# A change to a kernel

A Trainium2 kernel in raw Bass. Each change is traced through the code before it is run; then its result is given, and at the end why.

## The inputs

From the reference program:

~~~python
kernel_name = 'mk_macaron_d1_jaxref_r8_c119d0'
~~~

The reference program's inputs, by name, type and shape:

~~~text
L0_attn_hidden_states: float32 [4, 512, 256]
L0_attn_wq_a: float32 [256, 64]
L0_attn_q_a_norm_w: float32 [64]
L0_attn_wq_b: float32 [64, 2048]
L0_attn_wkv_a: float32 [256, 128]
L0_attn_kv_a_norm_w: float32 [64]
L0_attn_wkv_b: float32 [64, 2048]
L0_attn_wo: float32 [1024, 256]
L0_ffn_gate_kernel: float32 [256, 8]
L0_ffn_w0_kernel: float32 [8, 256, 512]
L0_ffn_w1_kernel: float32 [8, 256, 512]
L0_ffn_wo_kernel: float32 [8, 512, 256]
~~~

## The kernel

This version passes the check below. Parts that the changes do not touch are left out, as marked.

~~~python
import math
from contextlib import ExitStack
import numpy as np
import concourse.bass as bass
from concourse import mybir
F32 = mybir.dt.float32
F32R = mybir.dt.float32r
I32 = mybir.dt.int32
U32 = mybir.dt.uint32
ALU = mybir.AluOpType
ACT = mybir.ActivationFunctionType
AX = mybir.AxisListType
P = 128
B, S, D = 4, 512, 256
T = B * S
NT = T // P
GT = S // P
# ... lines 18 to 20 left out
E, TOPK, MLP = 8, 2, 512
MC = MLP // P
REGION = T + P
TILES = (T * TOPK + E * (P - 1)) // P
SPARE = TILES - T * TOPK // P
# ... lines 26 to 29 left out
NH, HD, ROPE = 16, 64, 64
HALF = ROPE // 2
PAIRS = NH // 2
SCALE = (HD + ROPE) ** -0.5
NPAIR = B * PAIRS
LN_EPS, RMS_EPS = 1e-5, 1e-6
F32_SHARED = 13 * S + P
PT_WORDS = 10 * GT * P
F32R_SHARED = 8 * S + PT_WORDS + B * GT * HD + 4 * 3 * P
BY_ACT, BY_DVE = (2, 3, 6), (0, 1, 4, 5, 7)
AHEAD = 3
def rope_tables():
    base, factor, fast, slow, orig, mscale = 10000.0, 40.0, 32.0, 1.0, 512, 0.707
    ex = np.arange(0, ROPE, 2, dtype=np.float64) / ROPE
    extra, inter = 1.0 / base ** ex, 1.0 / (factor * base ** ex)
    corr = lambda rot: ROPE * math.log(orig / (rot * 2 * math.pi)) / (2 * math.log(base))
    low, high = max(math.floor(corr(fast)), 0), min(math.ceil(corr(slow)), ROPE - 1)
    if low == high:
        high = high + 0.001
    ramp = np.clip((np.arange(HALF, dtype=np.float64) - low) / (high - low), 0.0, 1.0)
    freq = inter * ramp + extra * (1.0 - ramp)
    ang = np.outer(np.arange(S, dtype=np.float64), freq)
    m = (0.1 * mscale * math.log(factor) + 1.0) / 1.0
    return (np.cos(ang) * m).astype(np.float32), (np.sin(ang) * m).astype(np.float32)
# ... lines 54 to 60 left out
C_KSIN = C_KCOS + GT * HALF
C_COS = C_KSIN + GT * HALF
C_SIN = C_COS + S
C_ALL = C_SIN + S
def constants():
    c = np.zeros((P, C_ALL), np.float32)
    c[:, C_ID:C_ID + P] = np.eye(P)
    c[:, C_UP:C_UP + P] = np.triu(np.ones((P, P)), 1)
    c[:, C_ONE:C_ONE + P] = 1.0
    c[:, C_IOTA:C_IOTA + E] = np.arange(E)
    c[:, C_BASE:C_BASE + E] = np.arange(E) * REGION
    c[:, C_J:C_J + TILES] = np.arange(TILES)
    c[:, C_STEP:C_STEP + NT] = np.arange(NT) * P
    c[:, C_HALF:C_HALF + NT] = -0.5
    cos, sin = rope_tables()
# ... lines 76 to 82 stand in the diff
    def __init__(self, eng, sem):
        self.eng, self.sem, self.done = eng, sem, 0
    def step(self, ins):
        ins.then_inc(self.sem, 1)
        self.done += 1
    def settle(self):
        self.eng.wait_ge(self.sem, self.done)
def build(nc, x_in, wq_a, qn_w, wq_b, wkv_a, kvn_w, wkv_b, wo, gate, w0, w1, wout, const, ids_in, out):
    xs = nc.dram_tensor("rows_by_expert", [E * REGION + SPARE * P, ROW], F32, kind="Internal").ap()
    xd = nc.dram_tensor("x_after_moe", [T, D], F32, kind="Internal").ap()
    invd = nc.dram_tensor("inverse_sums", [NPAIR, 2 * S], F32, kind="Internal").ap()
    atd = nc.dram_tensor("attended_transposed", [B * PAIRS * P, S], F32, kind="Internal").ap()
    ctx = ExitStack()
    with ctx:
        def sb(name, shape, dt=F32):
            return ctx.enter_context(nc.sbuf_tensor(name, shape, dt))
        def sem(name):
            return ctx.enter_context(nc.semaphore(name))
        def sems(name, n):
            return [sem(f"{name}{k}") for k in range(n)]
        bank = [ctx.enter_context(nc.psum_tensor(f"bank{k}", [P, 512], F32)) for k in range(8)]
        wraw = sb("expert_weights", [P, 2, WEXP])
        whi = sb("expert_weights_high", [P, 2 * WEXP], F32R)
        wlo_at = -(-nc.sbuf_base // 32) * 32
        wlo = sb("expert_weights_low", [P, 2 * WEXP], F32R)
        wlo_plain = nc.alloc_sbuf_tensor_at("expert_weights_low_plain", [P, 2 * WEXP], F32, offset=wlo_at)
        parts = sb("split_rows_and_inner", [P, 2 * (3 * D + MLP)], F32R)
        cst = sb("constants", [P, C_ALL])
        ids = sb("token_ids", [P, NT], I32)
        gate_sb = sb("gate_weights", [P, KC, E])
        wproj = sb("attention_in_weights", [P, KC, 3 * HD])
        norm_w = sb("latent_norm_weights", [P, 2])
        rows = [sb(f"rows{u}", [P, GT, TOPK, ROW]) for u in range(2)]
        wpair = sb("query_weights", [P, PAIRS, 3, P])
        rows.append(wpair[:, :, :, :].rearrange("p a s n -> p (a s n)")[:, 0:GT * TOPK * ROW]
                    .rearrange("p (t k n) -> p t k n", t=GT, k=TOPK))
        wvo = sb("value_out_weights", [P, PAIRS, D])
        zrow = sb("empty_rows", [P, ROW])
# ... lines 121 to 127 stand in the diff
            n = int(np.prod(shape))
            v = small[:, used[0]:used[0] + n]
            used[0] += n
            assert used[0] <= 1160
            if dt != F32:
                v = v.bitcast(dt)
            names = "abcd"[:len(shape)]
            return v.rearrange(f"p ({' '.join(names)}) -> p {' '.join(names)}", **dict(zip(names, shape)))
        def area(at, shape, parts=P):
            n = int(np.prod(shape))
            v = shared[0:parts, at:at + n]
            names = "abcd"[:len(shape)]
            return v.rearrange(f"p ({' '.join(names)}) -> p {' '.join(names)}", **dict(zip(names, shape)))
        def split_area(t, at, shape):
            n = int(np.prod(shape))
            names = "abcd"[:len(shape)]
            return t[:, at:at + n].rearrange(f"p ({' '.join(names)}) -> p {' '.join(names)}", **dict(zip(names, shape)))
# ... lines 145 to 150 left out
        qcos, qsin = cst[:, C_COS:C_SIN], cst[:, C_SIN:C_ALL]
# ... lines 152 to 194 left out
        xall = area(0, [NT, D])
        o = NT * D
        stage_q = area(o, [NH * 2 * HD])
        stage_kv = area(o + 2048, [NH * 2 * HD], HD)
        stage_o = area(o + 4096, [NH, D], HD)
        qnT = area(o + 8192, [NH, HD], HD)
        knT = area(o + 9216, [NH, HD], HD)
        vT = area(o + 10240, [NH, HD], HD)
        o = 2 * GT * D
        ge_tab = area(o, [TILES, E])
        o = 2 * GT * D
        xslot = [area(o + k * ROW, [ROW]) for k in range(3)]
        o += 3 * ROW + 2
        gated = area(o, [MLP])
        inter = area(o + MLP, [MLP])
        ysb = [area(o + 2 * MLP + k * D, [D]) for k in range(3)]
        kEh, kOh, cq = (split_area(whi, k * B * S, [B, S]) for k in range(3))
        kEl, kOl = (split_area(wlo, k * B * S, [B, S]) for k in range(2))
        prob = [area(k * S, [S]) for k in range(4)]
# ... lines 214 to 219 stand in the diff
        o += 8 * S
        pT = area(F32_SHARED + o, [10, GT, P])
        o += PT_WORDS
        values = area(F32_SHARED + o, [B, GT, HD])
        o += B * GT * HD
        wch, wcl = ([split_area(split, o + (2 * k + par) * 3 * P, [3, P]) for par in range(2)] for k in range(2))
        xTh, xTl = (split_area(parts, k * 3 * D, [3, KC, P]) for k in range(2))
        interTh, interTl = (split_area(parts, 6 * D + k * MLP, [MC, P]) for k in range(2))
# ... lines 228 to 230 left out
        xnT = late[:, m:m + KC * S].rearrange("p (c n) -> p c n", c=KC)
        psq = late[:, m:m + GT * 3 * HD].rearrange("p (t a n) -> p t a n", t=GT, a=3)
        m += KC * S
# ... lines 234 to 237 left out
        rt = [late[:, m + k * GT * HALF:m + (k + 1) * GT * HALF].rearrange("p (t n) -> p t n", t=GT) for k in range(4)]
        attl = [late[:, 0:PAIRS * S].rearrange("p (a n) -> p a n", a=PAIRS), area(F32_SHARED, [PAIRS, S])]
        x2group = [wlo_plain[:, 2 * B * S + k * GT * D:2 * B * S + (k + 1) * GT * D].rearrange("p (a n) -> p a n", a=GT)
                   for k in range(2)]
        xTr = [wvo[:, 0:KC * S // D, :].rearrange("p a n -> p (a n)").rearrange("p (c n) -> p c n", c=KC),
               area(F32_SHARED + PAIRS * S, [KC, S])]
        const_in, x_in_sem = sem("const_in"), sems("x_group_in", NG)
        attw_in, xd_copied = sem("attw_in"), sem("xd_copied")
        zrow_ready = sem("zrow_ready")
        own_v, own_a, own_p = sem("own_v"), sem("own_a"), sem("own_p")
        veps_ready, rstd_ready = sems("veps_ready", 3), sems("rstd_ready", 3)
        xn_ready, xn_psum = sems("xn_ready", 3), sems("xn_psum", 3)
        xn_sb0, xn_sb1 = sems("xn_sb_a", 3), sems("xn_sb_b", 3)
        xn_copied = sems("xn_copied", 2)
        logits_psum, diff_ready, e2_ready = sems("logits_psum", 2), sems("diff_ready", 2), sems("e2_ready", 2)
        mask_ready, ranks_psum = sems("mask_ready", 2), sems("ranks_psum", 2)
        slots_ready = sems("slots_ready", 2)
        scattered = [sems(f"scattered{f}_", 3) for f in range(2)]
        carry_ready, counts_psum, tables_ready, tails_zeroed = sems("carry_ready", 2), sems("counts_psum", 2), sems("tables_ready", 2), sems("tails_zeroed", 2)
        slots_in = [sems(f"slots_in{f}_", 3) for f in range(2)]
        w_in, whi_ready, wlo_ready = sems("expert_in", 2), sems("expert_high", 2), sems("expert_low", 2)
        outer_low_ready = sems("expert_outer_low", 2)
        xth_sb, ith_sb = sems("xt_high_sb", 2), sems("it_high_sb", 2)
        xt_psum, xt_sb = sems("xt_psum", 2), sems("xt_sb", 2)
        h0_psum, h1_psum = sems("h0_psum", 2), sems("h1_psum", 2)
        silu_ready, inter_ready = sems("silu_ready", 2), sems("inter_ready", 2)
# ... lines 264 to 278 stand in the diff
        pT_psum, pT_by_act, pT_by_dve = sem("pT_psum"), sem("pT_by_act"), sem("pT_by_dve")
        o_psum, raw_sb, squares_sb = sem("o_psum"), sem("raw_sb"), sem("squares_sb")
        pinv_ready, invT_psum, invT_sb, inv_stored = sem("pinv_ready"), sem("invT_psum"), sem("invT_sb"), sem("inv_stored")
        inv_in = sems("inv_in", 2)
        att_ready, att_stored = sem("att_ready"), sems("att_stored", 2)
        attl_in = sems("attl_in", 2)
        wo_psum, x2_ready, out_stored = sem("wo_psum"), sem("x2_ready"), sems("out_stored", 2)
        block = ctx.enter_context(nc.Block())
# ... lines 287 to 295 left out
        def among(p, *these):
            return isinstance(p, int) and p in these
        def tile(k):
            return k % 2, k // 2
        def query_bank(p, part):
            return bank[(7, 6, 3)[part]] if among(p, 0) else bank[7]
# ... lines 302 to 313 left out
        def _(sp):
# ... lines 315 to 328 left out
            def load_expert(f, e):
                to = wraw[:, bass.ds(e % 2, 1), :].rearrange("p a n -> p (a n)")
                for at, w, chunks, n in ((0, w0, KC, MLP), (KC * MLP, w1, KC, MLP), (2 * KC * MLP, wout, MC, D)):
                    sp.dma_start(to[:, at:at + chunks * n].rearrange("p (c n) -> p c n", c=chunks),
# ... lines 333 to 337 left out
            for k in range(SPARE):
                at = E * REGION + k * P
                sp.dma_start(xs[at:at + P, :], zrow[:, :]).then_inc(tails_zeroed[0], 16)
            def moe(f):
                sp.wait_ge(tables_ready[f], 1)
                for e in range(E // 2 if f else E):
                    n = sp.value_load(cnt_i[0:1, e:e + 1], min_val=0, max_val=T)
# ... lines 345 to 349 left out
                def load_rows(t, v, again):
                    at = sp.value_load(row_tab[0:1, bass.ds(t, 1)], min_val=0, max_val=E * REGION + (SPARE - 1) * P)
                    if again:
                        sp.wait_ge(tag_sb[f], t - 2)
                    sp.dma_start(xslot[v], xs[bass.ds(at, P), :]).then_inc(slots_in[f][v], 16)
# ... lines 355 to 373 left out
                for v in range(3):
                    sp.wait_ge(added[f][v], 16 * TILES // 3)
            moe(0)
            def load_prep(g):
                if g > 1:
                    sp.wait_ge(xn_psum[1], 2 * (g - 2) + 2)
                sp.dma_start(xprep[g % 2], xd[g * S:(g + 1) * S, :]
                             .rearrange("(t p) d -> p t d", p=P)).then_inc(x_in_sem[g % 2], 16)
# ... lines 382 to 387 stand in the diff
                sp.wait_ge(inv_stored, (p + 1) * 16)
                for hh in range(2):
                    sp.dma_start(inv[par][hh * HD:(hh + 1) * HD], invd[p:p + 1, hh * S:(hh + 1) * S].to_broadcast([HD, S])).then_inc(inv_in[par], 16)
            first = xd[0:S, :].rearrange("(t p) d -> p t d", p=P)
            for k in range(2):
# ... lines 393 to 404 stand in the diff
                    sp.wait_ge(xn_ready[2], (g - 1) * GT // GN[1])
                sp.dma_start(x2group[g % 2], xd[g * S:(g + 1) * S, :]
                             .rearrange("(t p) d -> p t d", p=P)).then_inc(x_in_sem[g % 2], 16)
            def load_attended(g):
                if g > 1:
                    sp.wait_ge(wo_psum, (g - 1) * GT)
                for v in range(2):
                    sp.wait_ge(att_stored[v], 16 * (g + 1) * PAIRS // 2)
                sp.dma_start(attl[g % 2], atd[g * PAIRS * P:(g + 1) * PAIRS * P, :]
# ... lines 414 to 417 left out
            for p in (NPAIR - 4, NPAIR - 3):
                store(p, p % 2)
                spread(p + 2, p % 2)
            sp.wait_ge(o_psum, NPAIR)
            load_attended(1)
            for p in (NPAIR - 2, NPAIR - 1):
                store(p, p % 2)
            for g in range(NG):
# ... lines 426 to 430 left out
                elif g + 2 == NG:
# ... lines 432 to 438 left out
        def _(pool):
            nc.gpsimd.memset(zrow[:, 0:D + 1], 0.0).then_inc(zrow_ready, 1)
            nc.gpsimd.memset(zrow[:, D + 1:ROW].bitcast(I32), SKIP).then_inc(zrow_ready, 1)
            def root(n, at, count):
                nc.gpsimd.tensor_tensor(rstd[:, bass.ds(at, count)], veps[:, bass.ds(at, count)],
# ... lines 444 to 453 left out
            def add_results(f, dst):
                def outer_low(e):
                    par = e % 2
                    pool.wait_ge(whi_ready[f], e * 3 + 3)
                    nc.gpsimd.tensor_tensor(wlo[:, bass.ds(par * WEXP + 2 * WPIECE, WPIECE)],
                                            wraw[:, bass.ds(par, 1), 2 * WPIECE:3 * WPIECE].rearrange("p a n -> p (a n)"),
                                            whi[:, bass.ds(par * WEXP + 2 * WPIECE, WPIECE)].bitcast(F32),
                                            ALU.subtract).then_inc(outer_low_ready[f], 1)
                pool.wait_ge(tables_ready[f], 2)
                for t in range(TILES):
                    v = t % 3
                    if t + 1 < TILES:
                        e = pool.value_load(split_tab[0:1, t + 1:t + 2], min_val=0, max_val=E - 1)
# ... lines 467 to 473 stand in the diff
                        compute_op=ALU.add).then_inc(added[f][v], 16)
                    if t + 1 < TILES:
                        with pool.If(e > 0):
                            outer_low(e)
            pool.wait_ge(const_in, 48)
            for g in range(NG):
                pool.wait_ge(veps_ready[0], g + 1)
                root(0, g * GT, GT)
            for g in range(NG):
                scatter(0, g)
# ... lines 484 to 496 stand in the diff
                pool.wait_ge(ropeB_sb, p + 1)
                nc.gpsimd.tensor_tensor(rope, ropeA, ropeB, ALU.add).then_inc(rope_ready, 1)
            def rope_lower(p, par):
                for hh in range(1 if among(p, 0) else 2):
                    rows_ = slice(hh * HD, (hh + 1) * HD)
                    pool.wait_ge(rope_high, p * 2 + hh + 1)
                    if hh == 1:
                        pool.wait_ge(rope_low, p * 2 + 1)
                    nc.gpsimd.tensor_tensor(ql[par][hh][rows_], rope[rows_], qh[par][hh][rows_].bitcast(F32),
                                            ALU.subtract).then_inc(rope_low, 1)
                pool.wait_ge(rope_low, p * 2 + 2)
            def multiply(p, par):
# ... lines 509 to 512 left out
                nc.gpsimd.tensor_tensor(att[par], raw[par], inv[par], ALU.mult).then_inc(att_ready, 1)
# ... lines 514 to 525 left out
            def norm_tiles(g):
                pool.wait_ge(rstd_ready[1], g + 2)
                for j in range(GT):
                    x = xprep[g % 2][:, j, :]
                    ins = G.tensor_scalar(x, x, mv[:, j:j + 1, 0:1].rearrange("p a b -> p (a b)"),
                                          rstd[:, j:j + 1], ALU.subtract, ALU.mult)
                ins.then_inc(xn_ready[1], 1)
            def turn_keys(g):
                pool.wait_ge(proj_sb, g * 2 + 2)
                for n, (x, table) in enumerate(((HD, kcos), (HD + 1, ksin), (HD + 1, kcos), (HD, ksin))):
                    own.step(G.tensor_tensor(rt[n], proj[:, :, x:2 * HD:2], table, ALU.mult))
            def scale_keys(g):
                own.settle()
                pool.wait_ge(k_low, g * 3)
                for at in (0, 2 * HD):
                    G.tensor_tensor(keys[:, :, at:at + HALF], rt[0], rt[1], ALU.subtract)
                    G.tensor_tensor(keys[:, :, at + HALF:at + HD], rt[2], rt[3], ALU.add)
                pool.wait_ge(rms_ready, g + 1)
                for k in range(2):
                    G.tensor_tensor(cqn[:, :, k * HD:(k + 1) * HD], proj[:, :, 2 * HD:3 * HD],
                                    rrms[:, :, 1:2].to_broadcast([P, GT, HD]), ALU.mult)
                G.tensor_tensor(keys[:, :, HD:2 * HD], proj[:, :, 0:HD],
                                rrms[:, :, 0:1].to_broadcast([P, GT, HD]), ALU.mult).then_inc(keys_ready, 1)
# ... lines 549 to 563 left out
            def pair(p, par):
                b, j = p // PAIRS + 1, p % PAIRS
# ... lines 566 to 569 left out
                if p + 3 < NPAIR:
                    load_weights(p + 3, 1 - par)
                if p + 1 < NPAIR:
# ... lines 573 to 582 left out
                if p + 2 < NPAIR:
                    rope_sum(p + 2)
            for p in range(NPAIR):
                pair(p, p % 2)
            multiply(NPAIR - 2, 0)
            multiply(NPAIR - 1, 1)
# ... lines 589 to 601 left out
        def _(act):
            own = Steps(act, own_a)
            def copy_rows(f, g):
                act.wait_ge(xn_ready[2 * f], g + 1)
                to = rows[g % 3][:, 0:GN[f], :, :]
                nc.scalar.copy(to[:, :, 1, 0:D], to[:, :, 0, 0:D]).then_inc(xn_copied[f], 1)
            def xt_out(n, g, dst, freed):
# ... lines 609 to 611 left out
                nc.scalar.copy(dst[:, 0, 0:w], bank[0][:, 0:w]).then_inc(xn_sb0[n], 1)
# ... lines 613 to 616 left out
            def fold_out(k, b, dst):
                for half in range(2):
                    act.wait_ge(fold_psum, 2 * k + half + 1)
                    nc.scalar.copy(dst[:, half * 8:half * 8 + 8, :].rearrange("p h n -> p (h n)"),
# ... lines 621 to 623 left out
            for g in range(NG):
# ... lines 625 to 634 left out
                elif g == 1:
                    nc.scalar.activation(stage_q, stage_q, ACT.Copy, scale=norm_w[:, 0:1]).then_inc(scaled_w, 1)
                elif g == 2:
# ... lines 638 to 641 left out
            def split_high(f, e, piece):
                par = e % 2
                nc.scalar.copy(whi[:, bass.ds(par * WEXP + piece * WPIECE, WPIECE)],
# ... lines 645 to 647 left out
            for k in range(2):
                act.wait_ge(fold_psum, 6 + k + 1)
                src = bank[6 + k][:, :].rearrange("p (a h n) -> p a h n", a=4, h=2)
                for hh in range(2):
                    last = nc.scalar.copy(wpair[:, 4 * k:4 * k + 4, 2, (1 - hh) * HD:(2 - hh) * HD], src[:, :, hh, :])
                last.then_inc(folded_w, 1)
                split_high(0, 0, k)
            for k in range(4):
                act.wait_ge(fold_psum, 8 + k + 1)
                nc.scalar.copy(wvo[:, 2 * k:2 * k + 2, :].rearrange("p a n -> p (a n)"), bank[k][:, :]).then_inc(folded_w, 1)
                split_high(0, (2 + k) // 3, (2 + k) % 3)
            def moe(f):
                def xt_high(t, v):
                    act.wait_ge(xt_psum[f], t + 1)
                    nc.scalar.copy(xTh[:, v, :, :].rearrange("p c n -> p (c n)"), bank[0][:, 0:D]).then_inc(xth_sb[f], 1)
                def it_high(t):
                    act.wait_ge(it_psum[f], t + 1)
                    nc.scalar.copy(interTh[:, :, :].rearrange("p c n -> p (c n)"), bank[6][:, :]).then_inc(ith_sb[f], 1)
# ... lines 666 to 687 left out
            def rows_out(g, c, b):
# ... lines 689 to 691 left out
                nc.scalar.copy(xnT[:, c, :], bank[b][:, :]).then_inc((xn_sb0, xn_sb1)[c][1], 1)
            def latents_out(g, half, b):
                act.wait_ge(proj_psum, g * 2 + half + 1)
                act.wait_ge(keys_ready, g)
                nc.scalar.copy(proj[:, 2 * half:2 * half + 2, :].rearrange("p t n -> p (t n)"), bank[b][:, 0:6 * HD]).then_inc(proj_sb, 1)
# ... lines 697 to 700 left out
            def high_keys(g, n, b):
                act.wait_ge(kT_psum, g * 3 + n + 1)
                nc.scalar.copy((kEh, cq, kOh)[n][:, g, :], bank[b][:, :]).then_inc(k_high, 1)
# ... lines 704 to 709 left out
            def exp(s, k, par, first):
                hh, qt = tile(k % 8)
                act.wait_ge(max_ready, s + 1)
                if not first:
# ... lines 714 to 716 left out
                                     accum_out=psum[par][:, hh * GT + qt:hh * GT + qt + 1]).then_inc(exp_ready, 1)
            def copy_pT(p, par, k):
                act.wait_ge(pT_psum, p * 8 + k + 1)
                if k == 2 and not among(p, 0):
                    act.wait_ge(o_psum, p)
                nc.scalar.copy(pT[:, pT_place(par, k), :, :],
                               bank[4 + k % 2][:, :].rearrange("p (c n) -> p c n", c=GT)).then_inc(pT_by_act, 1)
            def queries_latent(p, par, hh):
# ... lines 725 to 730 stand in the diff
                nc.scalar.copy(qh[par][hh][rows_], rope[rows_]).then_inc(rope_high, 1)
            def take_inverse(p):
                act.wait_ge(invT_psum, p + 1)
                act.wait_ge(inv_stored, p * 16)
                nc.scalar.copy(invT, bank[7][0:8, 0:P]).then_inc(invT_sb, 1)
            def pair(p, par):
                first, last = p == 0, p == NPAIR - 1
                b, j = p // PAIRS + 1, p % PAIRS
                for k in range(8):
                    s = p * 8 + k
                    if b < B and k == 4:
                        if j == 1:
                            rows_out(b, 0, 6)
                        elif j == 2:
                            latents_out(b, 0, 6)
                        elif j == 5:
                            high_keys(b, 0, 6)
                        elif j == 6:
                            high_keys(b, 2, 6)
                    if not (last and k > 5):
                        exp(s + 2, k + 2, par if k < 6 else 1 - par, first and k < 2)
                    if b < B and k == 7:
                        if j == 1:
                            rows_out(b, 1, 6)
                        elif j == 2:
                            latents_out(b, 1, 6)
# ... lines 757 to 762 stand in the diff
                        for hh in range(2):
                            queries_latent(p + 1, 1 - par, hh)
                    if k == (4 if first else 1) and not last:
                        for hh in range(2):
                            queries_rope(p + 1, 1 - par, hh)
                    if k == 2 and not first:
                        take_inverse(p - 1)
# ... lines 770 to 775 left out
            for p in range(NPAIR):
                pair(p, p % 2)
            take_inverse(NPAIR - 1)
# ... lines 779 to 792 left out
            for e in range(E // 2, E):
                n = act.value_load(cnt_i[0:1, e:e + 1], min_val=0, max_val=T)
# ... lines 795 to 797 left out
        def _(dve):
            own = Steps(dve, own_v)
            V = nc.vector
            def ln_stats(x, at, tiles, signal):
# ... lines 802 to 804 left out
                for j in range(tiles):
                    own.step(V.bn_aggr(mv[:, bass.ds(at + j, 1), :].rearrange("p a b -> p (a b)"), stats[:, j, :]))
                own.settle()
                ins = V.tensor_scalar(veps[:, bass.ds(at, tiles)],
                                      mv[:, bass.ds(at, tiles), 1:2].rearrange("p a b -> p (a b)"),
# ... lines 810 to 814 left out
            def ln_rows(n, x, at, g, u):
                for j in range(GN[n // 2]):
                    ins = V.tensor_scalar(rows[u][:, j, 0, 0:D], x[:, j, :],
                                          mv[:, bass.ds(at + j, 1), 0:1].rearrange("p a b -> p (a b)"),
                                          rstd[:, bass.ds(at + j, 1)], ALU.subtract, ALU.mult)
# ... lines 820 to 827 left out
            def choose(f, g):
# ... lines 829 to 840 left out
                V.tensor_tensor(diff[:, 0:n].unsqueeze(2), top[:, 0:n, 1:2], top[:, 0:n, 0:1], ALU.subtract).then_inc(diff_ready[f], 1)
# ... lines 842 to 853 left out
                V.tensor_scalar(to[:, :, 0, D:D + 1], rden[:, 0:n].unsqueeze(2), 0.5, None, ALU.mult)
                V.scalar_tensor_tensor(to[:, :, 1, D:D + 1], e2[:, 0:n].unsqueeze(2), 0.5, rden[:, 0:n].unsqueeze(2),
                                       ALU.mult, ALU.mult)
# ... lines 857 to 859 left out
            def find_slots(f, g):
# ... lines 861 to 867 left out
                own.step(V.tensor_tensor(pl1[:, 0:n], place[:, 0:n], hot1[:, 0:n], ALU.mult))
                own.step(V.tensor_tensor(pl2[:, 0:n], place[:, 0:n], hot2[:, 0:n], ALU.mult))
# ... lines 870 to 874 left out
            def tables(f):
# ... lines 876 to 893 left out
                own.step(V.tensor_tensor(ge_tab, ge_tab, ntile.unsqueeze(1).to_broadcast([P, TILES, E]), ALU.mult))
# ... lines 895 to 897 left out
                own.step(V.tensor_tensor(tfirst, cst[:, C_J:C_J + TILES], tfirst, ALU.subtract))
                own.step(V.tensor_scalar(trow, texp, float(REGION), None, ALU.mult))
                own.settle()
                own.step(V.scalar_tensor_tensor(trow, tfirst, float(P), trow, ALU.mult, ALU.add))
# ... lines 902 to 906 left out
                own.step(V.tensor_tensor(fresh[:, 1:TILES], texp[:, 1:TILES], texp[:, 0:TILES - 1], ALU.subtract))
                for ahead, tab in ((1, split_tab), (2, load_tab)):
# ... lines 909 to 911 left out
                    own.step(V.tensor_tensor(event, event, fresh, ALU.mult))
                    own.step(V.tensor_scalar(trow, texp, 1.0, None, ALU.add))
                    own.settle()
                    ins = V.tensor_tensor(tab, trow, event, ALU.mult)
# ... lines 916 to 919 left out
            def split_low(f, e, piece):
                par = e % 2
                dve.wait_ge(whi_ready[f], e * 3 + piece + 1)
                V.tensor_tensor(wlo[:, bass.ds(par * WEXP + piece * WPIECE, WPIECE)],
                                wraw[:, bass.ds(par, 1), piece * WPIECE:(piece + 1) * WPIECE].rearrange("p a n -> p (a n)"),
                                whi[:, bass.ds(par * WEXP + piece * WPIECE, WPIECE)].bitcast(F32),
                                ALU.subtract).then_inc((wlo_ready if piece < 2 else outer_low_ready)[f], 1)
            def moe(f):
                def xt_low(t, v):
                    dve.wait_ge(xth_sb[f], t + 1)
                    V.tensor_tensor(xTl[:, v, :, :].rearrange("p c n -> p (c n)"), bank[0][:, 0:D],
                                    xTh[:, v, :, :].rearrange("p c n -> p (c n)").bitcast(F32), ALU.subtract).then_inc(xt_sb[f], 1)
                def it_low(t):
                    dve.wait_ge(ith_sb[f], t + 1)
                    V.tensor_tensor(interTl[:, :, :].rearrange("p c n -> p (c n)"), bank[6][:, :],
                                    interTh[:, :, :].rearrange("p c n -> p (c n)").bitcast(F32), ALU.subtract).then_inc(it_sb[f], 1)
                def multiply(t):
                    dve.wait_ge(h1_psum[f], t + 1)
                    dve.wait_ge(silu_ready[f], t + 1)
                    V.tensor_tensor(inter, gated, bank[5][:, :], ALU.mult).then_inc(inter_ready[f], 1)
# ... lines 940 to 942 left out
                def scale(t, i, v):
# ... lines 944 to 947 left out
                    V.tensor_scalar(ysb[v], bank[7][:, 0:D], tag[:, bass.ds(t, 1), 0:1].rearrange("p a b -> p (a b)"),
                                    None, ALU.mult).then_inc(y_sb[f], 1)
# ... lines 950 to 983 left out
            own.step(V.tensor_scalar(carry, iota_e, 0.0, None, ALU.mult))
# ... lines 985 to 1003 left out
                find_slots(0, g)
            tables(0)
            dve.wait_ge(scattered[0][2], 16 * GT * TOPK)
            dve.wait_ge(scaled_w, 2)
            q_rope_w = stage_q.rearrange("p (a h n) -> p a h n", a=PAIRS, h=2)
            for two in range(2):
                src = q_rope_w[:, :, :, HD + two:2 * HD:2]
# ... lines 1011 to 1018 stand in the diff
                if 0 in tiles:
                    dve.wait_ge(x_in_sem[g % 2], (g // 2 + 2) * 16)
                    dve.wait_ge(xn_ready[1], g + 1)
                for j in tiles:
                    own.step(V.bn_stats(stats[:, j, :], xprep[g % 2][:, j, :]))
            def row_variance(g):
                own.settle()
# ... lines 1026 to 1030 left out
            def norm_tiles(g, tiles):
                dve.wait_ge(rstd_ready[1], g + (2 if g > 0 or GT - 1 in tiles else 1))
                for j in tiles:
                    x = xprep[g % 2][:, j, :]
                    ins = V.tensor_scalar(x, x, mv[:, j:j + 1, 0:1].rearrange("p a b -> p (a b)"),
                                          rstd[:, j:j + 1], ALU.subtract, ALU.mult)
                ins.then_inc(xn_ready[1], 1)
            def latent_variance(g):
# ... lines 1039 to 1041 left out
                V.tensor_scalar(rvar, ssq, 1.0 / HD, RMS_EPS, ALU.mult, ALU.add).then_inc(var2_ready, 1)
            def turn_keys(n):
                x, table = ((HD, kcos), (HD + 1, ksin), (HD + 1, kcos), (HD, ksin))[n]
                own.step(V.tensor_tensor(rt[n], proj[:, :, x:2 * HD:2], table, ALU.mult))
            def sum_keys(g):
                own.settle()
                dve.wait_ge(v_kept, g)
                for at in (0, 2 * HD):
                    own.step(V.tensor_tensor(keys[:, :, at:at + HALF], rt[0], rt[1], ALU.subtract))
                    own.step(V.tensor_tensor(keys[:, :, at + HALF:at + HD], rt[2], rt[3], ALU.add))
            def scale_latents(g):
                dve.wait_ge(rms_ready, g + 1)
                for k in range(2):
                    own.step(V.tensor_tensor(cqn[:, :, k * HD:(k + 1) * HD], proj[:, :, 2 * HD:3 * HD],
                                             rrms[:, :, 1:2].to_broadcast([P, GT, HD]), ALU.mult))
            def scale_values(g):
                V.tensor_tensor(keys[:, :, HD:2 * HD], proj[:, :, 0:HD],
                                rrms[:, :, 0:1].to_broadcast([P, GT, HD]), ALU.mult).then_inc(keys_ready, 1)
            def lower_keys(g, n, b):
                dve.wait_ge(k_high, g * 3 + n + 1)
                if n == 1:
                    V.tensor_tensor(cq[HD:P, g, :], bank[b][HD:P, :], cq[HD:P, g, :].bitcast(F32),
                                    ALU.subtract).then_inc(k_low, 1)
                else:
                    V.tensor_tensor((kEl, None, kOl)[n][:, g, :], bank[b][:, :], (kEh, None, kOh)[n][:, g, :].bitcast(F32),
                                    ALU.subtract).then_inc(k_low, 1)
            def prepare(b, j, k):
                if (j, k) == (0, 3) and b > 1:
                    row_variance(b)
                elif (j, k) == (3, 3):
                    latent_variance(b)
                elif (j, k) == (5, 5):
                    lower_keys(b, 0, 6)
                elif (j, k) == (5, 7):
                    lower_keys(b, 1, 6)
                elif (j, k) == (6, 5):
                    lower_keys(b, 2, 6)
                elif (j, k) == (7, 3) and b + 1 < B:
                    row_stats(b + 1, (0, 1))
                elif (j, k) == (7, 6) and b + 1 < B:
# ... lines 1082 to 1109 left out
                lower_keys(0, n, b)
            def row_max(s, k):
                dve.wait_ge(s_psum, s + 1)
                V.tensor_reduce(negmax[:, k % 8:k % 8 + 1], bank[k % 4][:, :], AX.X, ALU.max, negate=True).then_inc(max_ready, 1)
            def ropes(p, which):
                if which == 0:
                    dve.wait_ge(qa_psum, p + 1)
                    if not among(p, 0):
# ... lines 1118 to 1125 stand in the diff
                V.tensor_tensor(ql[par][hh][rows_], query_bank(p, 2)[rows_, :], qh[par][hh][rows_].bitcast(F32),
                                ALU.subtract).then_inc(qz_low, 1)
            def take_output(p, par):
                dve.wait_ge(o_psum, p + 1)
                if not among(p, 0, 1):
                    dve.wait_ge(att_ready, p - 1)
                V.tensor_copy(raw[par], bank[6][:, :]).then_inc(raw_sb, 1)
            def copy_pT(p, par, k):
                dve.wait_ge(pT_psum, p * 8 + k + 1)
                if k == 0 and not among(p, 0, 1):
                    dve.wait_ge(o_psum, p - 1)
                if k == 4 and not among(p, 0):
# ... lines 1138 to 1143 left out
            def pair(p, par):
                first, last = p == 0, p == NPAIR - 1
                for k in range(8):
                    if first and k in (1, 2):
                        ropes(1, k - 1)
                    if k == 2 and not first:
                        take_output(p - 1, 1 - par)
                        invert_sums(p - 1, 1 - par)
                    if k == (5 if first else 4) and not among(p, NPAIR - 2, NPAIR - 1):
                        ropes(p + 2, 0)
                    if k == 7 and not among(p, NPAIR - 2, NPAIR - 1):
# ... lines 1155 to 1157 left out
                    if k == (4 if first else 1) and not last:
# ... lines 1159 to 1162 left out
                    if p // PAIRS + 1 < B:
                        prepare(p // PAIRS + 1, p % PAIRS, k)
# ... lines 1165 to 1171 left out
            V.tensor_tensor(ql[0][1][HD:P], rope[HD:P], qh[0][1][HD:P].bitcast(F32), ALU.subtract).then_inc(rope_low, 1)
# ... lines 1173 to 1175 left out
            for p in range(NPAIR):
                pair(p, p % 2)
            invert_sums(NPAIR - 1, 1)
            take_output(NPAIR - 1, 1)
            own.step(V.tensor_scalar(carry, iota_e, 0.0, None, ALU.mult))
            own.settle()
            half = GN[1]
            for t in range(NT):
                h, first = t // half, t % half == 0
# ... lines 1185 to 1190 left out
                if first:
# ... lines 1192 to 1214 left out
        def _(pe):
# ... lines 1216 to 1244 left out
            def keep_busy(count, b):
                for n in range(count):
                    mm(bank[b][:, :], ident, cst[:, C_COS:C_COS + S], start=True, stop=True)
            def moe(f):
# ... lines 1249 to 1263 left out
                def hidden(t, v, at, part, between):
                    b, signal = ((bank[4], h0_psum), (bank[5], h1_psum))[part]
                    if part == 0:
# ... lines 1267 to 1270 left out
                    for c in range(KC):
                        high, low = xTh[:, v, c, :], xTl[:, v, c, :]
                        w = at + (part * KC + c) * MLP
                        mm(b[:, :], high, whi[:, bass.ds(w, MLP)], start=(c == 0), stop=False)
                        between(2 * c)
                        mm(b[:, :], high, wlo[:, bass.ds(w, MLP)], start=False, stop=False)
# ... lines 1277 to 1279 left out
                def outer(t, at):
                    pe.wait_ge(it_sb[f], t + 1)
                    pe.wait_ge(y_sb[f], t)
                    for c in range(MC):
                        w = at + 2 * KC * MLP + c * D
# ... lines 1285 to 1292 left out
                def both_hidden(i, k, e, at):
# ... lines 1294 to 1302 left out
                    hidden(t, k % 3, at, 0, inner)
                    hidden(t, k % 3, at, 1, next_rows)
                def three(i, first):
# ... lines 1306 to 1308 left out
                    if not first:
# ... lines 1310 to 1337 left out
            def fold_transpose(k, b, src, at):
                pe.wait_ge(scaled_w, 2 if k == 2 else 1)
                pe.wait_ge(wt_sb, 2 if k == 2 else 0)
                for h in range(NH):
                    last = tr(bank[b + h // 8][0:HD, (h % 8) * HD:(h % 8 + 1) * HD], src[:, h, at:at + HD], ident[0:HD, 0:HD])
# ... lines 1343 to 1346 left out
            for g in range(NG):
# ... lines 1348 to 1353 left out
                elif g == 2:
# ... lines 1355 to 1396 left out
            def turn_keys(g, n, b):
                pe.wait_ge(keys_ready, g + 1)
                for j in range(GT):
                    src = (keys[:, j, 0:P], cqn[:, j, :], keys[:, j, HD:HD + P])[n]
                    last = tr(bank[b][:, j * P:(j + 1) * P], src, ident)
# ... lines 1402 to 1407 left out
                turn_keys(0, n, b)
            def queries(p, par, part):
                src = cq[:, p // PAIRS, :]
                if part == 0:
                    pe.wait_ge(wcur_ready, p + 1)
                    if p % PAIRS == 0:
                        pe.wait_ge(k_low, p // PAIRS * 3 + 2)
                    if not among(p, 0):
# ... lines 1416 to 1423 stand in the diff
                    .then_inc((qa_psum, qb_psum, qz_psum)[part], 1)
            def scores(p, par, k):
                hh, qt = tile(k)
                if k == 0:
                    pe.wait_ge(rope_low, p * 2 + 2)
                    pe.wait_ge(qz_low, p * 2 + 2)
                    if p % PAIRS == 0:
                        pe.wait_ge(k_low, p // PAIRS * 3 + 3)
                high, low = (t[:, p // PAIRS, :] for t in ((kEh, kOh)[hh], (kEl, kOl)[hh]))
                q_high, q_low = (t[par][hh][:, qt * P:(qt + 1) * P] for t in (qh, ql))
                mm(bank[k % 4][:, :], q_high, high, start=True, stop=False)
                mm(bank[k % 4][:, :], q_high, low, start=False, stop=False)
                mm(bank[k % 4][:, :], q_low, high, start=False, stop=True).then_inc(s_psum, 1)
            def transposed(p, k, first):
# ... lines 1438 to 1441 left out
                elif not first:
# ... lines 1443 to 1446 left out
            def bank_back(b, j, second):
# ... lines 1448 to 1451 left out
                elif j == 2:
                    pe.wait_ge(proj_sb, b * 2 + second + 1)
                elif j == 5:
                    pe.wait_ge(k_low, b * 3 + second + 1)
                elif j == 6:
                    pe.wait_ge(k_low, b * 3 + 3)
            def attend(p, par):
                pe.wait_ge(v_kept, p // PAIRS + 1)
                pe.wait_ge(raw_sb, p)
                bank_back(p // PAIRS + 1, p % PAIRS, 1)
                wait_pT(pe, p, BY_ACT[-1])
                wait_pT(pe, p, BY_DVE[-1])
                for half in range(2):
                    for c in range(GT):
                        for hh in range(2):
                            a, b = (pT_place(par, half * 4 + n * 2 + hh) for n in range(2))
                            last = mm(bank[6][hh * HD:(hh + 1) * HD, half * 2 * P:(half + 1) * 2 * P].rearrange("p (t n) -> p t n", t=2),
                                      values[:, p // PAIRS, c, :], pT[:, a:b + 1:b - a, c, :], start=(c == 0), stop=(c == GT - 1))
# ... lines 1470 to 1473 left out
            def pair(p, par):
                first, last = p == 0, p == NPAIR - 1
                b, j = p // PAIRS + 1, p % PAIRS
                for k in range(8):
                    transposed(p, k, first)
                    if k + AHEAD < 8:
                        scores(p, par, k + AHEAD)
                    elif not last:
                        scores(p + 1, 1 - par, k + AHEAD - 8)
                    if k < 3 and first:
                        queries(1, 1, k)
                    if k == 0 and not first and not last:
                        queries(p + 1, 1 - par, 2)
                    if k == 1 and not first:
                        attend(p - 1, 1 - par)
                    if k == 2 and not first:
# ... lines 1490 to 1492 left out
                    if k == (4 if first else 3) and p + 2 < NPAIR:
                        queries(p + 2, par, 0)
                    if k == 3 and b < B:
                        pe.wait_ge(raw_sb, p)
                        if j == 1:
                            turn_rows(b, 0, 6)
                        elif j == 2:
                            project(b, 0, 6)
                        elif j == 5:
# ... lines 1502 to 1509 stand in the diff
                            turn_rows(b, 1, 6)
                        elif b < B and j == 2:
                            project(b, 1, 6)
                        elif b < B:
                            turn_keys(b, 1, 6)
            for part in range(3):
                queries(0, 0, part)
            keep_busy(3, 1)
# ... lines 1518 to 1520 left out
            for p in range(NPAIR):
                pair(p, p % 2)
            pe.wait_ge(invT_sb, NPAIR - 1)
            inverse_transpose(NPAIR - 1, 1)
            attend(NPAIR - 1, 1)
            half = GN[1]
            for t in range(NT):
# ... lines 1528 to 1530 left out
                if t == 1:
                    pe.wait_ge(raw_sb, NPAIR)
                pe.wait_ge(x2_ready, max(t - 1, 0))
                for a in range(PAIRS):
                    last = mm(bank[5 + j % 2][:, 0:D], attl[g % 2][:, a, j * P:(j + 1) * P], wvo[:, a, :],
                              start=(a == 0), stop=(a == PAIRS - 1))
# ... lines 1537 to 1542 left out
                elif h > 0:
# ... lines 1544 to 1557 left out
def kernel(**inputs):
# ... lines 1559 to 1562 left out
    arrays = {name: np.ascontiguousarray(inputs[name]) for name in _INS}
    arrays["const_tables"], arrays["token_ids_in"] = const, ids
    args = [nc.dram_tensor(n, a.shape, mybir.dt.from_np(a.dtype), kind="ExternalInput").ap() for n, a in arrays.items()]
    out = nc.dram_tensor("out", (B, S, D), F32, kind="ExternalOutput").ap()
# ... lines 1567 to 1569 left out
~~~

## The check

Each version is built for the chip and then run in the instruction-level simulator with its race detector on. The run must end, and the outputs must be finite and agree with the reference within bounds. A version can fail by a data race, a semaphore race, a deadlock, NaN or inf, wrong values, a read of memory that it has not written, or a refusal by the build. The simulator fills memory that was never written with NaN and refuses most reads of bytes that still belong to an earlier tile.

## Change 1, to the kernel above

~~~diff
--- before.py
+++ after.py
@@ -76,7 +76,7 @@
     c[:, C_KCOS:C_KSIN] = cos.reshape(GT, P, HALF).transpose(1, 0, 2).reshape(P, -1)
     c[:, C_KSIN:C_COS] = sin.reshape(GT, P, HALF).transpose(1, 0, 2).reshape(P, -1)
     c[:, C_COS:C_SIN] = np.tile(cos.T, (4, 1))
-    c[:, C_SIN:C_ALL] = np.tile(sin.T, (4, 1))
+    c[:, C_SIN:C_ALL] = np.concatenate([-sin.T, sin.T, -sin.T, sin.T])
     ids = (np.arange(NT)[None, :] * P + np.arange(P)[:, None]).astype(np.int32)
     return c, ids
 class Steps:
@@ -121,7 +121,7 @@
         rank_ops = sb("rank_operands", [P, 2 * P + GT * E + E], F32R)
         small = sb("small", [P, 1160])
         shared_at = -(-nc.sbuf_base // 32) * 32
-        shared = sb("shared", [P, F32_SHARED + F32R_SHARED])
+        shared = sb("shared", [P, F32_SHARED + F32R_SHARED + S])
         split = nc.alloc_sbuf_tensor_at("shared_split", [P, F32R_SHARED], F32R, offset=shared_at + 4 * F32_SHARED)
         used = [0]
         def tiny(shape, dt=F32):
@@ -214,6 +214,7 @@
         ropeA, ropeB, rope = (area((4 + k) * S, [S]) for k in range(3))
         raw, inv, att = ([area((7 + 2 * n + k) * S, [S]) for k in range(2)] for n in range(3))
         invT = area(13 * S, [P], 8)
+        unturned = area(F32_SHARED + F32R_SHARED, [S])
         o = 0
         qh, ql = ([[split_area(split, o + (4 * k + 2 * par + hh) * S, [S]) for hh in range(2)] for par in range(2)]
                   for k in range(2))
@@ -264,15 +265,16 @@
         it_psum, it_sb = sems("it_psum", 2), sems("it_sb", 2)
         y_psum, y_sb = sems("y_psum", 2), sems("y_sb", 2)
         tag_sb = sems("tag_sb", 2)
-        add_due = sems("add_due", 2)
+        pool_issue = sem("pool_issue")
         added = [sems(f"added{f}_", 3) for f in range(2)]
         scaled_w, fold_psum, wt_sb = sem("scaled_w"), sem("fold_psum"), sem("wt_sb")
         folded_w, wa_ready = sem("folded_w"), sem("wa_ready")
         proj_psum, proj_sb, var2_ready, rms_ready = sem("proj_psum"), sem("proj_sb"), sem("var2_ready"), sem("rms_ready")
         keys_ready, kT_psum = sem("keys_ready"), sem("kT_psum")
         k_high, k_low, v_kept = sem("keys_high"), sem("keys_low"), sem("values_kept")
-        wc_high, wc_low_due, wcur_ready = (sem(f"query_weights_{k}") for k in ("high", "low_due", "ready"))
+        wc_high, wcur_ready = (sem(f"query_weights_{k}") for k in ("high", "ready"))
         qa_psum, qb_psum, qz_psum = sem("qa_psum"), sem("qb_psum"), sem("qz_psum")
+        unturned_sb, turned_in = sem("queries_unturned"), sem("queries_turned")
         ropeA_sb, ropeB_sb, rope_ready = sem("ropeA_sb"), sem("ropeB_sb"), sem("rope_ready")
         qz_high, qz_low, rope_high, rope_low = sem("qz_high"), sem("qz_low"), sem("rope_high"), sem("rope_low")
         s_psum, max_ready, exp_ready = sem("s_psum"), sem("max_ready"), sem("exp_ready")
@@ -382,6 +384,12 @@
             def store(p, par):
                 sp.wait_ge(att_ready, p + 1)
                 sp.dma_start(atd[p * P:(p + 1) * P, :], att[par]).then_inc(att_stored[par], 16)
+            def turn_queries(p):
+                sp.wait_ge(unturned_sb, p - 1)
+                sp.wait_ge(rope_ready, p)
+                for a in range(4):
+                    b = a + 1 - 2 * (a % 2)
+                    sp.dma_start(ropeB[a * HALF:(a + 1) * HALF], unturned[b * HALF:(b + 1) * HALF]).then_inc(turned_in, 16)
             def spread(p, par):
                 sp.wait_ge(invT_sb, p + 1)
                 sp.dma_start(invd[p:p + 1, :].rearrange("a (k q) -> (a k) q", k=8), invT).then_inc(inv_stored, 16)
@@ -393,12 +401,17 @@
                 sp.dma_start(xprep[0][:, 2 * k:2 * k + 2, :], first[:, 2 * k:2 * k + 2, :]).then_inc(x_in_sem[2 * k], 16)
             for g in range(1, 3):
                 load_prep(g)
+            turn_queries(2)
             spread(0, 0)
+            turn_queries(3)
             spread(1, 1)
+            turn_queries(4)
             load_prep(3)
             for p in range(NPAIR - 4):
                 store(p, p % 2)
                 spread(p + 2, p % 2)
+                if p + 5 < NPAIR:
+                    turn_queries(p + 5)
             def load_x(g):
                 if g > 1:
                     sp.wait_ge(out_stored[g % 2], 16)
@@ -467,7 +480,7 @@
                     pool.wait_ge(y_sb[f], t + 1)
                     if t > 0:
                         pool.wait_ge(added[f][(v - 1) % 3], (t - 1) // 3 * 16 + 16)
-                    pool.sem_inc(add_due[f], 1)
+                    pool.sem_inc(pool_issue, 1)
                     nc.gpsimd.indirect_dma_start(
                         out=dst, out_offset=bass.IndirectOffsetOnAxis(ap=tag[:, t, 1:2].bitcast(U32), axis=0),
                         in_=ysb[v], in_offset=None, bounds_check=T - 1, oob_is_err=False,
@@ -484,13 +497,15 @@
             pool.wait_ge(xd_copied, 16)
             add_results(0, xd)
             def load_weights(p, par):
-                src = wpair[:, p % PAIRS, :, :]
+                parts_ = slice(0, 3) if among(p, 0, 1) else slice(0, 3, 2)
+                src = wpair[:, p % PAIRS, parts_, :]
                 if p > 1:
                     pool.wait_ge(qz_psum, p - 1)
-                nc.gpsimd.tensor_copy(wch[par], src).then_inc(wc_high, 1)
+                nc.gpsimd.tensor_copy(wch[par][:, parts_, :], src).then_inc(wc_high, 1)
                 pool.wait_ge(wc_high, p + 1)
-                pool.sem_inc(wc_low_due, 1)
-                nc.gpsimd.tensor_tensor(wcl[par], src, wch[par].bitcast(F32), ALU.subtract).then_inc(wcur_ready, 1)
+                pool.sem_inc(pool_issue, 1)
+                nc.gpsimd.tensor_tensor(wcl[par][:, parts_, :], src, wch[par][:, parts_, :].bitcast(F32),
+                                        ALU.subtract).then_inc(wcur_ready, 1)
             def rope_sum(p):
                 if not among(p, 0):
                     pool.wait_ge(rope_low, p * 2)
@@ -725,6 +740,11 @@
                 act.wait_ge(qz_psum, p + 1)
                 rows_ = (slice(HD, P), slice(0, HD))[hh]
                 nc.scalar.copy(qh[par][hh][rows_], query_bank(p, 2)[rows_, :]).then_inc(qz_high, 1)
+            def queries_unturned(p):
+                act.wait_ge(qa_psum, p + 1)
+                if not among(p, 2):
+                    act.wait_ge(turned_in, (p - 2) * 64)
+                nc.scalar.copy(unturned, bank[7][:, :]).then_inc(unturned_sb, 1)
             def queries_rope(p, par, hh):
                 act.wait_ge(rope_ready, p + 1)
                 rows_ = (slice(0, HD), slice(HD, P))[hh]
@@ -757,6 +777,8 @@
                             squares(b)
                         elif j == 5:
                             high_keys(b, 1, 6)
+                    if k == (5 if first else 4) and p + 2 < NPAIR:
+                        queries_unturned(p + 2)
                     if k in BY_ACT:
                         copy_pT(p, par, k)
                     if k == (3 if first else 0) and not last:
@@ -1011,8 +1033,7 @@
                 for hh in range(2):
                     at = hh * HD
                     V.tensor_copy(wpair[:, :, 0, at + two * HALF:at + (two + 1) * HALF], src[:, :, hh, :])
-                    last = V.tensor_scalar(wpair[:, :, 1, at + (1 - two) * HALF:at + (2 - two) * HALF], src[:, :, hh, :],
-                                           -1.0 if two else 1.0, None, ALU.mult)
+                    last = V.tensor_copy(wpair[:, 0:2, 1, at + (1 - two) * HALF:at + (2 - two) * HALF], src[:, 0:2, hh, :])
             last.then_inc(wa_ready, 1)
             moe(0)
             def row_stats(g, tiles):
@@ -1118,8 +1139,13 @@
                         dve.wait_ge(rope_ready, p)
                     V.tensor_tensor(ropeA, query_bank(p, 0)[:, :], qcos, ALU.mult).then_inc(ropeA_sb, 1)
                 else:
-                    dve.wait_ge(qb_psum, p + 1)
-                    V.tensor_tensor(ropeB, query_bank(p, 1)[:, :], qsin, ALU.mult).then_inc(ropeB_sb, 1)
+                    if among(p, 0, 1):
+                        dve.wait_ge(qb_psum, p + 1)
+                        turned = query_bank(p, 1)[:, :]
+                    else:
+                        dve.wait_ge(turned_in, (p - 1) * 64)
+                        turned = ropeB
+                    V.tensor_tensor(ropeB, turned, qsin, ALU.mult).then_inc(ropeB_sb, 1)
             def latent_lower(p, par, hh):
                 rows_ = (slice(HD, P), slice(0, HD))[hh]
                 dve.wait_ge(qz_high, p * 2 + 1 + hh)
@@ -1416,8 +1442,11 @@
                         pe.wait_ge(qz_low, p * 2)
                     if not among(p, 0, 1, 2):
                         pe.wait_ge(invT_sb, p - 2)
+                elif among(p, 1):
+                    pe.wait_ge((ropeA_sb, ropeB_sb)[part - 1], p + 1)
                 elif not among(p, 0):
-                    pe.wait_ge((ropeA_sb, ropeB_sb)[part - 1], p + 1)
+                    pe.wait_ge(ropeA_sb, p + 1)
+                    pe.wait_ge(unturned_sb, p - 1)
                 to = query_bank(p, part)
                 mm(to[:, :], wch[par][:, part, :], src, start=True, stop=False)
                 mm(to[:, :], wcl[par][:, part, :], src, start=False, stop=True)\
@@ -1502,8 +1531,6 @@
                             turn_keys(b, 0, 6)
                         elif j == 6:
                             turn_keys(b, 2, 6)
-                    if k == 6 and p + 2 < NPAIR:
-                        queries(p + 2, par, 1)
                     if k == 6 and j in (1, 2, 5):
                         bank_back(b, j, 0)
                         if b < B and j == 1:
~~~

### Trace

1. The hunks in order.
   - `constants`: the C_SIN table becomes [-sin, sin, -sin, sin].
   - `shared` grows by S words, and `unturned` takes those words.
   - `add_due` and `wc_low_due` give way to `pool_issue`; `unturned_sb` and `turned_in` are new.
   - SP gains `turn_queries`, with calls for 2, 3, 4 and then p + 5.
   - Pool increments `pool_issue`. `load_weights` takes parts 0 and 2 only from p = 2 on.
   - ACT gains `queries_unturned`, bank 7 to `unturned`, at k = 4 (5 in the first pair).
   - DVE fills weight part 1 for two pairs only, and `ropes(p, 1)` works in place on `ropeB`.
   - PE changes the waits before part 2 and drops `queries(p + 2, par, 1)` at k = 6.

2. Is the sign right? Before, odd elements (`two` = 1) went to the first half of part 1 with -1.0, and even ones to the second half with 1.0. Now both are plain copies, and the table carries -sin on partitions 0-31 and 64-95. The product is the same. `sin.T` is [32, 512], so four blocks give 128 rows. Key rotation reads C_KSIN, which is not altered.

3. Is the swap right? For a = 0, 1, 2, 3, b = 1, 0, 3, 2. `ropeB[0:32]` takes `unturned[32:64]`, the odd half of head 0, as part 1 did. Both heads are covered and all 128 rows are written.

4. Does anything read an unwritten weight? `wpair[:, 0:2, 1, ...]` serves p = 0 and 1, the only p for which `load_weights` takes part 1. At p = 8, `p % PAIRS` is 0 but the slice is `0:3:2`, two parts. On PE, `wch[par][:, 1]` is read only by part 1 queries. Those are `queries(0, 0, 1)` and `queries(1, 1, 1)`, since the k = 6 call is gone. Closed.

5. Space. Taking ROW = 258 and WEXP = 3072, as the printed slices imply, bytes per partition padded to 32 are: three expert buffers 73728, parts 10240, constants 7008, ids and gate 128, wproj 1536, norm_w 32, rows 16512, wpair 12288, wvo 8192, zrow 1056, rank_ops 1184, small 4640. That is 136544. `shared` was 18560 words and is now 19072, or 76288 bytes. The total is 212832. The Trainium skill's SBUF page gives about 208 KiB usable, 212992. It barely fits on this count; the lines defining `late` are left out, so any storage of its own cannot be added.

6. Semaphore count: three go and three come. `pool_issue` is incremented by Pool only and no printed line waits on it.

7. Is `ropeB` free when the DMAs write it? `turn_queries(p)` waits `rope_ready >= p`, so the sum for p-1 has read it. For p = 2 it waits 2; for p = 31 it waits 31. Source: `unturned_sb >= p - 1`, which is 1 for p = 2 and 30 for p = 31, the exact copy count for 2..p.

8. Can increments of another turn meet a wait? DVE waits `(p - 1) * 64`: 64 at p = 2, 1920 at p = 31. Four DMAs give 64 per turn. Turn p+1 cannot issue until `rope_ready >= p + 1`, which follows DVE's `ropeB_sb` for p and so DVE's own wait. ACT waits `(p - 2) * 64` before refilling `unturned`, and turn p needs that refill first. Each wait therefore needs all its increments, and full counts mean the data landed, as the Trainium skill's DMA page says.

9. Does bank 7 survive long enough? PE's part 2 for p >= 2 waits `ropeA_sb >= p + 1` and `unturned_sb >= p - 1`. Both readers of part 0 are finished. For p = 1 the old waits remain. Part 0 still waits `qz_low` and `invT_sb`. The removed k = 6 call took only a ropeA wait with it, now made by part 2.

10. Deadlock in SP's order? Turn 2 needs ACT pair 0, k = 5. `spread(0)` needs ACT `take_inverse(0)` at pair 1, k = 2; turn 3 needs pair 1, k = 4. DVE needs turn 3 at pair 1, k = 7. In the middle, iteration q = 7 runs store(7), spread(9), then turn 12. `spread(9)` needs pair 10, k = 2; turn 12 needs `queries_unturned(12)` at pair 10, k = 4; DVE needs it at pair 10, k = 7. Store 7 needs `multiply(7)`. The trailing calls for NPAIR-2 and NPAIR-1 suggest it sits in Pool pair 9, though its line is left out. `load_prep(3)` waits `xn_psum[1] >= 4`, met in pair 1. Last is q = 26, turn 31. No cycle appears.

11. ACT at pair p, k = 4 waits `qa_psum >= p + 3`. PE issues that query at k = 3, behind scores(6) only, whose bank does not depend on this ACT copy. In the first pair it is PE k = 4 against ACT k = 5. It progresses.

12. Two readers of bank 7: DVE `ropeA = bank7 * qcos` and ACT `copy(unturned, bank[7])` both wait on the same `qa_psum`, and nothing orders them against each other. The Trainium skill's PSUM page says ScalarE and VectorE reads of one bank and quadrant collide on the chip. As memory accesses, neither writes the bank, so their order changes no value; it is a conflict only if the checker models read against read. This stays open as the main risk.

13. In-place `ropeB`: both SBUF inputs start at partition 0, output and input coincide, and the DMA wait precedes it. Pool then waits `ropeB_sb`. The order holds.

14. Weighing: values, counts, lifetimes and progress close. The riskiest new access is ACT's read of bank 7. Its overwrite is closed by `pe.wait_ge(unturned_sb, p - 1)`; its overlap with DVE's read is left as a risk rather than an ordinary data race. The forecast is a pass, with bank conflict as the leading alternative.

Verdict before the run: it passes the check (chance of passing: 71 in 100).

### Result

The version failed with a data race.

~~~text
PsumBankConflict: PSUM bank conflict (core 0): DVE READ(bank7) and the earlier Activation READ(bank7) both use PSUM bank 7, partitions 0-31, and nothing orders them: the earlier instruction is Activation instruction #196 and engine DVE is only synchronized with Activation instructions through #191.
Prior Instruction I-6429 : ACT TensorCopy wait:S[qa_psum]>=3 out=[dt.float32@shared_set+18560:[[19072, 128], [1, 512]]] in=[dt.float32@bank7_set:[[512, 128], [1, 512]]]  update:S[queries_unturned]++1
Current Instruction I-9524 : DVE TensorTensor wait:S[rope_ready]>=2 out=[dt.float32@shared_set+2048:[[19072, 128], [1, 512]]] in=[dt.float32@bank7_set:[[512, 128], [1, 512]], dt.float32@constants_set+727:[[1751, 128], [1, 512]]] op=AluOpType.mult  update:S[ropeA_sb]++1
  Fil
~~~

## Trying a fix

Step 12 left this open. Activation #196, I-6429 (`qa_psum` >= 3), is `queries_unturned(2)`; DVE I-9524 (`rope_ready` >= 2) is `ropes(2, 0)`. Both read bank 7, and DVE knows Activation only through #191. ACT's new copy must wait for that turn's `ropeA_sb`, `p + 1`.

~~~diff
--- before.py
+++ after.py
@@ -743,4 +743,5 @@
             def queries_unturned(p):
                 act.wait_ge(qa_psum, p + 1)
+                act.wait_ge(ropeA_sb, p + 1)
                 if not among(p, 2):
                     act.wait_ge(turned_in, (p - 2) * 64)
~~~

DVE's read now completes before ACT's in every turn. The next `ropeA_sb` increment follows part 2's `unturned_sb` wait, so the count is safe. The new risk is deadlock: ACT at k = 4 (5 in the first pair) waits for DVE's multiply of the same k, which on the printed lines needs only earlier ACT work. Left-out waits, or a later fault hidden so far, keep some doubt; a pass is likely. Chance of passing: 83 in 100.

The patched version passed the check.

The pass confirms that the wait orders the two reads and that no deadlock or second fault follows in the simulator; the patched version was not run on a chip. The patch cures the fault and keeps the whole change. ACT's `qa_psum` wait and PE's `ropeA_sb` wait before part 2 are now implied by other waits, which is harmless. The try says that ACT's copy "must" wait, but either order of the two reads would do: `ropes(p, 0)` could instead wait on `unturned_sb` for p >= 2. That version was not run, and whether it makes progress rests partly on left-out lines.

## Why change 1 failed

Two engines may not use one PSUM bank and quadrant at once, two reads included: the PSUM page that step 12 cites states it and the detector enforces it. Before the change DVE alone read part 0 of a query. ACT read only part 2, and DVE's reads of that part waited for ACT through `qz_high`.

On a chip, the same page reports `PSUM_COLLISION` (status 1004) and mostly wrong reader data when a ScalarE and a VectorE read overlap there. Whether this kernel's timing makes them overlap was not run.

The trace in hindsight. Step 12 found the pair, then went wrong: "it is a conflict only if the checker models read against read". The check as stated lists a data race without naming PSUM banks, but the page that the step cited counts reads against reads, and so does the detector. With no wait between the readers, the finding was strong enough to forecast a failure by data race. Step 14 repeated the slip by setting the overlap apart from "an ordinary data race".

Step 9 looked at the next overwrite of bank 7. PE's two waits do protect it, but they say nothing of the order between the readers. The patched version's pass bears out steps 8 and 10 on counts and progress. Step 11's "behind scores(6) only" is not exact: `transposed(p, k, first)` comes before the scores at the same k, and its waits are partly left out. Its conclusion that the kernel progresses stands by the pass.

Step 5's total rests on an assumed ROW and WEXP; that the kernel fits is settled by the build, which accepted it.

To carry over. When a change gives a PSUM bank and quadrant a second user on another engine, even if both only read, look for a wait, or a chain of waits through other engines, that orders the two accesses; a shared wait on the producer and a later writer's waits on both do not order them.
